# A change to a kernel

A Trainium2 kernel in raw Bass. Each change is traced through the code before it is run; then its result is given, and at the end why.

## The inputs

From the reference program:

~~~python
kernel_name = 'mk_gnn_resnorm_d2_gnn_r8_3687d6'
~~~

The reference program's inputs, by name, type and shape:

~~~text
x: float32 [12500, 64]
src: int32 [200000]
dst: int32 [200000]
edge_attr_64: float32 [200000, 64]
edge_weight: float32 [200000]
L1_gnn_WQ: float32 [64, 64]
L1_gnn_bQ: float32 [64]
L1_gnn_WK: float32 [64, 64]
L1_gnn_bK: float32 [64]
L1_gnn_WE: float32 [64, 64]
L1_gnn_bE: float32 [64]
L1_gnn_WV: float32 [64, 64]
L1_gnn_bV: float32 [64]
~~~

## The kernel

This version passes the check below. Parts that the changes do not touch are left out, as marked.

~~~python
import math
from contextlib import ExitStack
import concourse.bass as bass
from concourse import mybir
F32 = mybir.dt.float32
BF16 = mybir.dt.bfloat16
I32 = mybir.dt.int32
U32 = mybir.dt.uint32
ALU = mybir.AluOpType
ACT = mybir.ActivationFunctionType
AX = mybir.AxisListType.X
P = 128
STEPS = 10
ALPHA = 0.1
EPS = 1e-5
HEADS = 8
GT = 4
GE = GT * P
CG = 4
CT = CG * GT
CE = CG * GE
NB = 10
ROUND = 12582912.0
TILES = 1568
PAIRS = TILES // 2
RUN = 8
DENSE_TILES = 992
DENSE_COLS = 5120
GROUP = 1024
FIRST_COLS = 128
TPI = 6
SLOTS = 15
ROWS = 6
DENSE_ITERS = 94
AGG = 16 * P
STREAMS = 4
CHUNKS = [(19, 0), (16, 2), (36, 1), (36, 1), (36, 1), (35, 1), (35, 1), (35, 1)]
LOAD_ROUNDS = (5, 5, 3)
HB = 4
FAR = 17
LN_BLOCKS = 14
KVQ_BLOCKS = 7
EDGE_BUFS = 6
KV_BUFS = 4
BASE_TURNS = 24
PUT_BUFS = 3
ARENA = 29696
class Chain:
    def __init__(self, eng, sem, base=0):
        self.eng, self.sem, self.base, self.n = eng, sem, base, 0
    def __call__(self, ins):
        self.n += 1
        ins.then_inc(self.sem, 1)
        self.eng.wait_ge(self.sem, self.base + self.n)
def general(nc, ctx, sem, x, src, dst, edge_attr, edge_weight, WQ, bQ, WK, bK, WE, bE, WV, bV, out):
    N, D = x.shape
    E = src.shape[0]
    DH = D // HEADS
    NJ = -(-N // P // (2 * NB)) * 2 * NB
    NP = N // NJ
    assert NP * NJ == N and NP <= P
    assert NJ % (2 * NB) == 0 and D == 64 and DH * HEADS == D
    NT = P * NJ
    NCH = -(-E // CE)
    assert NCH % 2 == 0
    PAIRS = NCH // 2
    EP = NCH * CE
    NQ = EP // GE
    QB = -(-NQ // P)
    NT_TILES = NQ * GT
    WRAP = 2 * CG
    NODE_PAIRS = NJ // (2 * NB)
    NODE_BLOCKS = 2 * NODE_PAIRS
    ALL_PARTS = [(0, 5), (5, STEPS - 6), (STEPS - 1, 1)]
    assert all(n * PAIRS * 16 * CT < 65536 for _, n in ALL_PARTS)
    ZERO_ROW = EP
    QF = E // GE
    REST = E - QF * GE
    node_rows = nc.dram_tensor("any_node_rows", [NT, D], F32).ap()
    edge_rows = nc.dram_tensor("edge_rows", [EP + P, D], F32).ap()
    same_rows = nc.dram_tensor("same_rows", [(NQ + WRAP) * GE], BF16).ap()
    attr_rows = nc.dram_tensor("attr_rows", [EP, D], F32).ap()
    kv_rows = nc.dram_tensor("any_kv_rows", [NT, 2 * D], F32).ap()
    q_starts = nc.dram_tensor("q_starts", [EP + NT, D], F32).ap()
    node_rows_v = node_rows.rearrange("(p j) f -> p (j f)", j=NJ)
    kv_rows_v = kv_rows.rearrange("(p j) f -> p j f", j=NJ)
    def by_group(rows):
        return rows[0:rows.shape[0] - P, :].rearrange("(g p u) f -> p g (u f)", p=P, u=GT)
    attr_rows_v = attr_rows.rearrange("(g p u) f -> p g u f", p=P, u=GT)
    q_starts_v = q_starts[0:EP, :].rearrange("(g p u) f -> p g u f", p=P, u=GT)
    def sb(name, shape, dt=F32):
        return ctx.enter_context(nc.sbuf_tensor("any_" + name, shape, dt))
# ... lines 93 to 140 left out
    HOT = 2 * P + 3 * NJ
    HB = 4
    HOT_ITERS = NT_TILES // (8 * HB)
# ... lines 144 to 152 left out
    x1_ps_all = ctx.enter_context(nc.psum_tensor("any_banks", [P, 8, GE], F32))
    fwd, back, proj = x1_ps_all[:, 0:4, :], x1_ps_all[:, 4:6, :], x1_ps_all[:, 6:8, :]
    x1T_ps = x1_ps_all[:, 5:8, :].rearrange("p b e -> p (b e)")
    def kvq_ps(r):
        return x1_ps_all[:, r, :]
# ... lines 158 to 181 left out
    class EdgeSems:
        def __init__(self, name, parts):
            def one(what):
                return sem(f"{what}_{name}")
            def pair(what):
                return [sem(f"{what}_{name}{b}") for b in range(2)]
# ... lines 188 to 203 left out
    S_ALL = EdgeSems("all", len(ALL_PARTS))
    S_ATT = EdgeSems("att", 1)
# ... lines 206 to 225 left out
    def wait_count(eng, sem, count):
        eng.wait_ge(sem, count)
        eng.sem_inc(passed, 1)
    FREE_G = 2 * CG
    FREE_F = 2
    FREE_B = 2
    PG = 2 * CG
    def att_group(i, idx):
        idx_pair, in_pair = idx // PG, idx % PG
        return (i + idx_pair if idx_pair else i), in_pair // CG, in_pair % CG
    def att_pairs(eng, pair):
        pair(0, True, False)
        with eng.Fori(1, PAIRS - 1) as i:
            pair(i, False, False)
        pair(PAIRS - 1, False, True)
    def run_sp(sp):
# ... lines 242 to 266 left out
        def zero_ends(S, F):
            rows, half = edge_rows, P // 2
            end = rows.shape[0] - P
            for b in range(2):
                sp.dma_start(rows[end + b * half:end + (b + 1) * half, :], zeros[0:half, 0:D]).then_inc(S.rows_stored[b], 16)
        def load_same(S, b, at):
            rows = P if S is S_ATT else D
            sp.dma_start(same[0:rows, b, :], same_rows[at].partition_broadcast(rows)).then_inc(S.same_ready[b], 16)
        def edge_chunk(S, F, q, i, b):
            c = q * 2 + b
            sp.wait_ge(S.scan_done, c * CG + CG + FREE_F)
            load_same(S, b, bass.ds(i * (2 * CE) + (2 * F + b + 2) * CE, CE))
            sp.wait_ge(S.out_copied, c * CG + CG + FREE_B)
            sp.dma_start(by_group(edge_rows)[:, bass.ds(i * (2 * CG) + b * CG, CG), :],
                         rows_out[:, b, :, :].rearrange("p (g u) f -> p g (u f)", u=GT)).then_inc(S.rows_stored[b], 16)
        def first_marks(S, F):
            sp.dma_start(same_rows[NQ * GE:(NQ + WRAP) * GE].rearrange("(p i) -> p i", i=GE),
                         same_rows[F * 2 * CE:(F + 1) * 2 * CE].rearrange("(p i) -> p i", i=GE)).then_inc(S.restarted, 16)
            sp.wait_ge(S.restarted, 16)
            sp.dma_start(same_rows[NQ * GE:NQ * GE + 1].rearrange("(p i) -> p i", i=1), zeros[0:1, 0:1].bitcast(BF16)[:, 0:1]).then_inc(S.restarted, 16)
            sp.wait_ge(S.restarted, 32)
            for b in range(2):
                load_same(S, b, slice((NQ + b * CG) * GE, (NQ + (b + 1) * CG) * GE))
        def store_steps(S, F, parts):
            n_pairs = PAIRS - F
            first_marks(S, F)
# ... lines 293 to 307 left out
            for b in range(2):
                sp.wait_ge(S.same_ready[b], 16 * (1 + STEPS * n_pairs))
        store_steps(S_ALL, 0, ALL_PARTS)
        with sp.Fori(0, NODE_PAIRS) as j:
# ... lines 312 to 322 left out
        def load_attr(b, at):
            for grp in range(CG):
                for a, of in enumerate((attr_rows_v, q_starts_v)):
                    sp.dma_start(attr_in[:, b, grp * GT:(grp + 1) * GT, a * D:(a + 1) * D],
                                 of[:, at(grp), :, :].rearrange("p g u f -> p (g u) f")).then_inc(attr_loaded[b], 16)
        for b in range(2):
            load_attr(b, lambda grp: slice(b * CG + grp, b * CG + grp + 1))
        def attr_load(i, b):
            sp.wait_ge(attrT_done, (i * 2 + b + 1) * CG + 2)
            load_attr(b, lambda grp: bass.ds(i * (2 * CG) + (b + 2) * CG + grp, 1))
# ... lines 333 to 344 left out
    def run_pool(pool):
# ... lines 346 to 358 left out
        def gather_ends(S, k, F):
            for b in range(2):
                wait_count(pool, S.rows_stored[b], (k + 1) * (16 * (PAIRS - F)) + 16)
            with pool.Fori(0, NODE_PAIRS) as j:
                for b in range(2):
                    n = (k * NODE_PAIRS + j) * 2 + b
                    wait_count(pool, S.end_staged, n + 1)
                    wait_count(pool, S.node_done, n + 1)
                    for t in range(NB):
                        g.indirect_dma_start(out=ends_in[:, b, t, :], out_offset=None, in_=edge_rows,
                                             in_offset=bass.IndirectOffsetOnAxis(ap=end_st[:, b, t:t + 1].bitcast(U32), axis=0)).then_inc(S.ends_gathered[b], 16)
        def gather_steps(S, F, parts):
            n_pairs = PAIRS - F
            for part, (k0, n_steps) in enumerate(parts):
# ... lines 373 to 403 left out
    def run_act(act):
# ... lines 405 to 426 left out
        def copy_out(S, q, b, g):
            G = (q * 2 + b) * CG + g
            act.wait_ge(S.back_done, G + 1 + FREE_G)
            nc.scalar.activation(rows_out[:, b, g * GT:(g + 1) * GT, :], back[:, g % 2, 0:GT * D].rearrange("p (t f) -> p t f", f=D), ACT.Copy).then_inc(S.out_copied, 1)
        def scale_steps(S, F, parts):
            n_pairs = PAIRS - F
            act.sem_inc(S.scaled_done, FREE_G)
# ... lines 434 to 437 left out
                    def pair(i):
                        q = k * n_pairs + i
                        for b in range(2):
                            act.wait_ge(S.gathered[part][b], (kk * n_pairs + i + 1) * (16 * CT))
                            act.wait_ge(S.fwd_done, (q * 2 + b) * CG + CG)
                            for g in range(CG):
                                for t in range(g * GT, (g + 1) * GT):
                                    last = nc.scalar.activation(scaled[:, b, t, :], rows_in[:, b, t, :], ACT.Copy, scale=w_st[:, b, t:t + 1])
                                last.then_inc(S.scaled_done, 1)
                            act.wait_ge(S.rows_stored[b], q * 16 + 16)
                            for g in range(CG):
                                copy_out(S, q, b, g)
# ... lines 450 to 460 left out
        def attr_copy(q, b, g):
            G = (q * 2 + b) * CG + g
            act.wait_ge(attrT_done, G + 1 + 2)
            act.wait_ge(eproj_done, G + 1)
            nc.scalar.activation(attrT[0:D, g % 2, :].rearrange("p (u e) -> p u e", u=GT),
                                 fwd[0:D, g % 2, :].rearrange("p (e u) -> p u e", u=GT), ACT.Copy).then_inc(attrT_copied, 1)
        def copy_att(q, b, g):
            if g == 0:
                act.wait_ge(S_ATT.rows_stored[b], q * 16 + 16)
            copy_out(S_ATT, q, b, g)
        def att_scores(i, first, last):
            for g in range(PG):
                act.wait_ge(clipped, i * PG + g + 1)
                nc.scalar.activation(score[:, g % 2, :, :], score[:, g % 2, :, :], ACT.Exp).then_inc(exp_done, 1)
                if not (first and g < 2):
                    copy_att(*att_group(i, g - 2))
                if not (last and g + 2 >= PG):
                    attr_copy(*att_group(i, g + 2))
# ... lines 479 to 486 left out
    def run_dve(dve):
# ... lines 488 to 521 left out
        def one_hots(i, n):
            dve.wait_ge(hots_used, i * 8 + n + 1)
            at = bass.ds(i * (8 * HB) + n * HB, HB)
            for digit, c, size, iota in ((dst_lo, P + NJ, NJ, iota_j), (src_lo, 2 * P + 2 * NJ, NJ, iota_j),
                                         (dst_hi, 0, P, iota_p), (src_hi, P + 2 * NJ, P, iota_p)):
                last = v.tensor_tensor(hots[:, n % 2, :, c:c + size], iota[:, 0:size].unsqueeze(1).broadcast_to([P, HB, size]),
                                       digit[:, at].unsqueeze(2).broadcast_to([P, HB, size]), ALU.is_equal)
            last.then_inc(hots_plain, 1)
# ... lines 530 to 571 left out
        def stage(S, b, at):
            v.tensor_copy(src_st[:, b, :], src_idx[:, at])
            v.tensor_copy(w_st[:, b, :], w_p[:, at]).then_inc(S.staged, 1)
        def stage_first(S, F):
            start = Chain(dve, S.vec_first)
            W, f = WRAP * GT, F * 2 * CT
            for a in (src_idx, w_p):
                last = v.tensor_copy(a[:, NT_TILES:NT_TILES + W], a[:, f:f + W])
            start(last)
            for b in range(2):
                stage(S, b, slice(f + b * CT, f + (b + 1) * CT))
                v.tensor_copy(end_st[:, b, :], end_idx[:, b * NB:(b + 1) * NB]).then_inc(S.end_staged, 1)
            dve.sem_inc(S.scan_done, FREE_F)
            dve.sem_inc(S.node_done, 2)
        def scan(S, q, b, g, bank):
            G = (q * 2 + b) * CG + g
            dve.wait_ge(S.fwd_done, G + 1 + FREE_G)
            dve.wait_ge(S.back_done, G + 1)
            if g == 0:
                dve.wait_ge(S.same_ready[b], (q + 1) * 16)
                before = sums[0:D, 1 - b, CE - 1:CE]
            else:
                before = sums[0:D, b, g * GE - 1:g * GE]
            dve.wait_ge(S.scan_done, G + FREE_F)
            v.tensor_tensor_scan(sums[0:D, b, g * GE:(g + 1) * GE], same[0:D, b, g * GE:(g + 1) * GE],
                                 bank, before, ALU.mult, ALU.add).then_inc(S.scan_done, 1)
        def sum_steps(S, F, parts):
            n_pairs = PAIRS - F
            per_block = 4
            stage_first(S, F)
            for k0, n_steps in parts:
                final = k0 == STEPS - 1
                with dve.Fori(0, n_steps) as kk:
# ... lines 605 to 610 left out
                    with dve.Fori(0, NODE_PAIRS) as j:
                        for b in range(2):
# ... lines 613 to 630 left out
                            v.tensor_copy(end_st[:, b, :], end_idx[:, bass.ds((j * 2 + b + 2) * NB, NB)]).then_inc(S.end_staged, 1)
            dve.wait_ge(S.node_stored, STEPS * (16 * NODE_BLOCKS) + 16)
        sum_steps(S_ALL, 0, ALL_PARTS)
        norm = Chain(dve, vec_ln)
        def layernorm(o, s, t, nth):
            s3, t3, o3 = (z[:, :].rearrange("p (j f) -> p j f", f=D) for z in (s, t, o))
            norm(v.tensor_reduce(stat[:, 0, :], s3, AX, ALU.add))
            norm(v.tensor_scalar(stat[:, 0, :], stat[:, 0, :], 1.0 / D, None, ALU.mult))
            norm(v.tensor_tensor(s3, s3, stat[:, 0, :].unsqueeze(2).broadcast_to([P, NJ, D]), ALU.subtract))
            norm(v.tensor_tensor(t3, s3, s3, ALU.mult))
            norm(v.tensor_reduce(stat[:, 1, :], t3, AX, ALU.add))
            norm(v.tensor_scalar(stat[:, 1, :], stat[:, 1, :], 1.0 / D, EPS, ALU.mult, ALU.add))
            dve.sem_inc(root_in, 1)
            dve.wait_ge(root_done, nth)
            norm(v.reciprocal(stat[:, 1, :], stat[:, 0, :]))
            norm(v.tensor_tensor(o3, s3, stat[:, 1, :].unsqueeze(2).broadcast_to([P, NJ, D]), ALU.mult))
# ... lines 647 to 665 left out
        def spread_queries(q, b, g):
            G = (q * 2 + b) * CG + g
            if g == 0:
                dve.wait_ge(S_ATT.same_ready[b], (q + 1) * 16)
                before = sums[D:2 * D, 1 - b, CE - 1:CE]
            else:
                before = sums[D:2 * D, b, g * GE - 1:g * GE]
            dve.wait_ge(attrT_done, G + 1 + 2)
            dve.wait_ge(q_scanned, G + 1)
            v.tensor_tensor_scan(sums[D:2 * D, b, g * GE:(g + 1) * GE], same[D:2 * D, b, g * GE:(g + 1) * GE],
                                 fwd[D:2 * D, g % 2, :], before, ALU.mult, ALU.add).then_inc(q_scanned, 1)
        EC = 6
# ... lines 678 to 707 left out
        def scan_messages(q, b, g):
            scan(S_ATT, q, b, g, fwd[0:D, 2 + g % 2, :])
# ... lines 710 to 721 left out
    def run_pe(pe):
        for S in (S_ALL, S_ATT):
# ... lines 724 to 752 left out
        nc.tensor.matmul(back[:, 0, 0:2 * NJ], zeros[:, 0:P], zeros[:, 0:2 * NJ], start=False, stop=True)
        nc.tensor.matmul(back[:, 1, 0:NJ], zeros[:, 0:P], zeros[:, 0:NJ], start=False, stop=True).then_inc(counted, 1)
        pe.wait_ge(totals_ready, 1)
        nc.tensor.matmul(proj[:, 0, 0:1], lower[:, :], first[:, 0:1], start=True, stop=True).then_inc(offsets_ready, 1)
        def turn_back(S, q, b, g):
            G = (q * 2 + b) * CG + g
            wait_count(pe, S.scan_done, G + 1 + FREE_F)
            wait_count(pe, S.out_copied, G + 1)
            for u in range(GT):
                last = nc.tensor.transpose(back[:, g % 2, u * D:(u + 1) * D], sums[0:D, b, g * GE + u:(g + 1) * GE:GT], ident[0:D, 0:D])
            last.then_inc(S.back_done, 1)
        def turn_steps(S, F, parts):
            n_pairs = PAIRS - F
            for k0, n_steps in parts:
                with pe.Fori(0, n_steps) as kk:
                    k = kk + k0
                    def pair(i):
                        q = k * n_pairs + i
                        for b in range(2):
                            for g in range(CG):
                                G = (q * 2 + b) * CG + g
# ... lines 774 to 798 left out
        def turn_attr(q, b, g):
            if g == 0:
                wait_count(pe, attr_loaded[b], (q + 1) * (2 * CG * 16))
            for u in range(GT):
                last = nc.tensor.transpose(fwd[:, g % 2, u::GT], attr_in[:, b, g * GT + u, :], ident[:, :])
            last.then_inc(attrT_done, 1)
        def project(q, b, g):
            G = (q * 2 + b) * CG + g
            wait_count(pe, attrT_copied, G + 1)
            for u in range(GT):
                nc.tensor.matmul(proj[:, g % 2, u * D:(u + 1) * D], attrT[:, g % 2, u * P:(u + 1) * P], w_e[:, :], start=True, stop=True)
            wait_count(pe, q_scanned, G + 2)
            for u in range(GT):
                last = nc.tensor.transpose(proj[:, g % 2, (GT + u) * D:(GT + u + 1) * D],
                                           sums[D:2 * D, b, g * GE + u:(g + 1) * GE:GT], ident[D:2 * D, D:2 * D])
            last.then_inc(eproj_done, 1)
        def turn_message(q, b, g):
            wait_count(pe, kv_used, (q * 2 + b) * CG + g + 1 + FREE_G)
            for u in range(GT):
                last = nc.tensor.transpose(fwd[0:D, 2 + g % 2, u::GT], msg[:, g, u, :], ident[:, :])
            last.then_inc(S_ATT.fwd_done, 1)
        def att_products(i, first, last):
            for g in range(PG):
                if not (first and g < 1):
                    turn_message(*att_group(i, g - 1))
                if not (first and g < 2):
                    turn_back(S_ATT, *att_group(i, g - 2))
                if not (last and g + 2 >= PG):
                    turn_attr(*att_group(i, g + 2))
                if not (last and g + 1 >= PG):
                    project(*att_group(i, g + 1))
# ... lines 830 to 840 left out
        at = (s + RUN / 2) * 2 * P / E
# ... lines 842 to 868 left out
def pieces(lo, hi, size):
    at = lo
    while at < hi:
        n = min(hi - at, size - at % size)
        yield at - lo, at % size, n
        at += n
def fast(nc, ctx, sem, flag, early, x, src, dst, edge_attr, edge_weight, WQ, bQ, WK, bK, WE, bE, WV, bV, out):
    N, D = x.shape
    E = src.shape[0]
    DH = D // HEADS
    assert D == 64 and DH * HEADS == D
    NB = -(-N // P)
    NT = NB * P
    LAST = N - (NB - 1) * P
    NQ = TILES // 4
    QB = -(-NQ // P)
    QF = E // GE
    REST = E - QF * GE
    FULL = (QB - 1) * P
    assert TILES * P >= E and 0 < REST < GE and QF >= FULL
    RUNS = window_starts(E, N, NT - P)
    BASE = [first + slope * r for _, n, first, slope in RUNS for r in range(n)]
    assert len(BASE) == PAIRS and all(a <= b <= a + P for a, b in zip(BASE, BASE[1:])) and BASE[-1] + P >= NT
    assert BASE[DENSE_TILES // 2 - 1] + P <= DENSE_COLS
    GROUPS = -(-DENSE_COLS // GROUP)
    WIDTH = [min(GROUP, DENSE_COLS - g * GROUP) for g in range(GROUPS)]
    ITERS = (TILES - DENSE_TILES) // TPI
    UNITS = NB * GROUPS
    DENSE_BLOCKS = DENSE_COLS // P
    assert DENSE_BLOCKS * P == DENSE_COLS and WIDTH[-1] > 512
    GROUP_BLOCKS = [range(8 * g, min(8 * g + 8, DENSE_BLOCKS)) for g in range(GROUPS)]
    FIRST_BLOCK = BASE[DENSE_TILES // 2] // P
    LATE = DENSE_BLOCKS - FIRST_BLOCK
    assert GROUP_BLOCKS[-1][0] <= FIRST_BLOCK < DENSE_BLOCKS
    assert ITERS * TPI == TILES - DENSE_TILES and ITERS % 2 == 0 and DENSE_TILES % 2 == 0
    node_rows = [nc.dram_tensor(f"node_rows{h}", [NT, D], F32).ap() for h in range(2)]
    kv_rows = nc.dram_tensor("kv_rows", [NT, 2 * D], F32).ap()
    q_rows = nc.dram_tensor("q_rows", [NT, D], F32).ap()
    key_rows = nc.dram_tensor("key_rows", [TILES * P], F32).ap()
    dense = nc.dram_tensor("dense", [(GROUPS * NT + 1) * GROUP, 1], F32).ap()
    dense_v = dense.rearrange("(r c) o -> r (c o)", c=GROUP)
    def sb(name, shape, dt=F32):
        return ctx.enter_context(nc.sbuf_tensor(name, shape, dt))
# ... lines 912 to 917 left out
    halves = sb("halves", [P, D])
    iota_f = sb("iota_f", [P, P])
    earlier = sb("earlier", [P, P])
# ... lines 921 to 934 left out
    banks = ctx.enter_context(nc.psum_tensor("banks", [P, 8, 512], F32))
    class Carver:
        def __init__(self):
            self.at = 0
        def __call__(self, *shape, dt=F32):
            n = math.prod(shape)
            z = arena[:, self.at:self.at + n]
            self.at += n
            assert self.at <= ARENA
            z = z if dt == F32 else z.bitcast(dt)
            if len(shape) == 1:
                return z
            names = "abcd"[:len(shape)]
            return z.rearrange(f"p ({' '.join(names)}) -> p {' '.join(names)}", **dict(zip(names[1:], shape[1:])))
# ... lines 949 to 954 left out
    ROW = max(n + 2 * near for near, n in enumerate(LOAD_ROUNDS)) * P
# ... lines 956 to 980 left out
    agg = carve(AGG)
# ... lines 982 to 1006 left out
    carve.at = edges_end
# ... lines 1008 to 1035 left out
    scattered = sem("scattered")
    window_added = sem("window_added")
    window_read = sem("window_read")
    turned = sem("turned")
    sum_copied = sem("sum_copied")
    sum_turned = sem("sum_turned")
    sum_read = sem("sum_read")
    updated = sem("updated")
    step_vec = sem("step_vec")
# ... lines 1045 to 1074 left out
    def windows(first_pair, n, per):
        win, off = [], []
        for i in range(n):
            b = BASE[first_pair + i * per:first_pair + (i + 1) * per]
            win.append((b[0], min(b[-1] + P, NT) - b[0]))
            off.append([z - b[0] for z in b])
            assert b[-1] + P - b[0] <= 256
        return win, off
    def finished(win, first_block):
        done, b = [[] for _ in win], first_block
        for i in range(len(win)):
            upto = win[i + 1][0] if i + 1 < len(win) else NT
            while b < NB and (b + 1) * P <= upto:
                done[i].append(b)
                b += 1
            assert len(done[i]) <= 4
        assert b == NB
        return done
    WIN, OFF = windows(DENSE_TILES // 2, ITERS, TPI // 2)
    DONE = finished(WIN, FIRST_BLOCK)
    ATT = TILES // 8
    A_WIN, A_OFF = windows(0, ATT, 4)
    A_DONE = finished(A_WIN, 0)
    LAST_BLOCKS = list(GROUP_BLOCKS[-1])
    BLOCK_AT = [b for b in range(NB) if b not in LAST_BLOCKS] + LAST_BLOCKS
    UNIT = [(g, j) for g in range(GROUPS) for j in BLOCK_AT]
    UNIT_AT = [n * DENSE_ITERS // UNITS for n in range(UNITS)]
    GROUP_AT = {UNIT_AT[(g + 1) * NB - 1] + 1: g for g in range(GROUPS)}
    UPDATES = []
    for i in range(ITERS + 2):
        if i >= 2:
            late = [b for b in DONE[i - 2] if b >= DENSE_BLOCKS]
            if late:
                UPDATES.append(("tail", i, late))
        if i in GROUP_AT:
            UPDATES.append(("dense", i, GROUP_AT[i]))
    assert max(GROUP_AT) < ITERS + 2
    UPDATED_AT = {}
    for n, (kind, i, what) in enumerate(UPDATES):
        for b in (what if kind == "tail" else GROUP_BLOCKS[what]):
            UPDATED_AT[b] = n
    assert len(UPDATED_AT) == NB
    ROUNDS = DENSE_TILES // STREAMS
    ROUND_OF = [(c, i) for c, (n, near) in enumerate(CHUNKS) for i in range(n)]
    CHUNK_AT = [STREAMS * sum(n for n, near in CHUNKS[:c]) for c in range(len(CHUNKS))]
    assert len(ROUND_OF) == ROUNDS and all(n >= FAR + 2 for n, near in CHUNKS if not near)
    LOADS = [(c, i, min(LOAD_ROUNDS[near], n - i)) for c, (n, near) in enumerate(CHUNKS) for i in range(0, n, LOAD_ROUNDS[near])]
    LOAD_OF = [(n, i) for n, (c, first, m) in enumerate(LOADS) for i in range(m)]
    HOT_BATCHES = TILES // HB
    def round_tiles(r):
        c, i = ROUND_OF[r]
        return [CHUNK_AT[c] + s * CHUNKS[c][0] + i for s in range(STREAMS)]
    def hots_upto(rnd):
        return (rnd + 1) * HOT_BATCHES // ROUNDS
    def att_buf(a):
        return dst_end if a == ATT - 1 else dst_in[:, a % EDGE_BUFS, :]
    def flag_sp(sp):
        sp.wait_ge(pads_set, 1)
        for a, nat in ((dst, dst_nat), (src, src_nat), (edge_weight, w_nat)):
            done = w_loaded if a is edge_weight else nat_loaded
            sp.dma_start(nat[:, 0:QB - 1, :], a[0:FULL * GE].rearrange("(r p i) -> p r i", p=P, i=GE)).then_inc(done, 16)
            sp.dma_start(nat[0:QF - FULL, QB - 1, :], a[FULL * GE:QF * GE].rearrange("(p i) -> p i", i=GE)).then_inc(done, 16)
            sp.dma_start(nat[QF - FULL:QF - FULL + 1, QB - 1, 0:REST], a[QF * GE:E].rearrange("(p i) -> p i", p=1)).then_inc(done, 16)
        sp.wait_ge(blank_set, 1)
        sp.dma_start(dense_v[0:1, :], blank[0:1, :]).then_inc(early.first_cleared, 16)
        clear(sp, 0, 0, FIRST_COLS).then_inc(early.first_cleared, 16)
    def clear(sp, g, c0, c1):
        at = 1 + g * NT
        return sp.dma_start(dense_v[at:at + NT, c0:c1].rearrange("(j p) c -> p j c", p=P), blank[:, c0:c1].unsqueeze(1).broadcast_to([P, NB, c1 - c0]))
    def run_sp(sp):
        sp.wait_ge(rows_loaded[0], 32)
        for g in range(GROUPS):
            clear(sp, g, 0 if g else FIRST_COLS, WIDTH[g]).then_inc(dense_cleared[g], 16)
        for to, of in ((w_kvq[0:D, 0:D], WK), (w_kvq[0:D, D:2 * D], WV), (w_kvq[0:D, 2 * D:3 * D], WQ)):
            sp.dma_start(to, of).then_inc(tables, 16)
# ... lines 1150 to 1162 left out
        sp.wait_ge(hots_used, HOT_BATCHES)
        for k in range(STEPS):
            for m in range(UNITS):
                n = k * UNITS + m
# ... lines 1167 to 1206 left out
    def flag_pool(pool):
# ... lines 1208 to 1217 left out
        for at, n, first, slope in RUNS:
            last = pool.iota(base_v[:, at:at + n, :], pattern=[[slope, n], [0, 2]], base=first, channel_multiplier=0, allow_small_or_imprecise_dtypes=True)
        last.then_inc(consts, 1)
        pool.wait_ge(consts, 3)
        pool.affine_select(out=halves[:, :], in_=halves[:, :], compare_op=ALU.not_equal, fill=1.0, base=0, pattern=[[-1, D]], channel_multiplier=1).then_inc(consts, 1)
        pool.wait_ge(consts, 4)
        pool.affine_select(out=halves[:, :], in_=halves[:, :], compare_op=ALU.not_equal, fill=1.0, base=-D, pattern=[[-1, D]], channel_multiplier=1).then_inc(consts, 1)
    def run_pool(pool):
        gp = nc.gpsimd
# ... lines 1227 to 1248 left out
        for k in range(STEPS):
            pool.wait_ge(node_stored, 16 * (1 + k * len(UPDATES)))
            for i in range(ITERS):
                n = k * ITERS + i
# ... lines 1253 to 1259 left out
        for at, n, first, slope in RUNS:
# ... lines 1261 to 1271 left out
    def flag_act(act):
        pass
    def run_act(act):
# ... lines 1275 to 1278 left out
        def load_rows(n):
            c, i, m = LOADS[n]
            size, near = CHUNKS[c]
            at = (CHUNK_AT[c] + i - near) * P
            for a, of in enumerate((key_rows, edge_weight)):
                rows = of[at:at + size * STREAMS * P].rearrange("(s e) -> s e", s=STREAMS)[:, 0:(m + 2 * near) * P]
                act.dma_start(row_in[n % 2][a][:, :, 0:(m + 2 * near) * P], rows.partition_broadcast(P)).then_inc(rows_loaded[n % 2], 16)
# ... lines 1286 to 1307 left out
        for k in range(STEPS):
            to, u_new = node_rows[(k + 1) % 2], u_of[(k + 1) % 2]
            copied = 0
            for n, (kind, i, what) in enumerate(UPDATES):
# ... lines 1312 to 1319 left out
                if k + 1 == STEPS:
                    continue
                act.wait_ge(updated, k * len(UPDATES) + n + 1)
                blocks = GROUP_BLOCKS[what] if kind == "dense" else what
                j0, m = blocks[0], len(blocks)
# ... lines 1325 to 1332 left out
        def copy_attr(a):
            act.wait_ge(attr_turned, a + 1)
            if a >= 2:
                act.wait_ge(qe_made, a - 1)
            nc.scalar.activation(attrT[:, a % 2, :], banks[:, 4, :], ACT.Copy).then_inc(attr_copied, 1)
        def set_bias(a):
            nc.scalar.activation(banks[:, 2 + a % 2, :], e_bias[:, :, :].rearrange("p t f -> p (t f)"), ACT.Copy).then_inc(bias_set, 1)
# ... lines 1340 to 1367 left out
    Y_AFTER = [[] for _ in range(ATT + 2)]
# ... lines 1369 to 1372 left out
    def exp_ps(a):
        at = P + 8 * BASE_TURNS + a % 2 * 8 * HEADS
        return banks[:, 7, at:at + 8 * HEADS].rearrange("p (t h) -> p t h", h=HEADS)
    def by_node(z, j0, j1):
        return z[:, j0 * D:j1 * D].rearrange("p (j f) -> p j f", f=D)
    def spread(z, n):
        return z.unsqueeze(2).broadcast_to([P, n, D])
# ... lines 1380 to 1422 left out
    def run_dve(dve, linked):
# ... lines 1424 to 1461 left out
        def hots(n):
            if n >= 2:
                dve.wait_ge(hots_used, n - 1)
            at = slice(n * HB, (n + 1) * HB)
            def is_digit(to, digit, size):
                return v.tensor_tensor(to, iota_f[:, 0:size].unsqueeze(1).broadcast_to([P, HB, size]), digit[:, at].unsqueeze(2).broadcast_to([P, HB, size]), ALU.is_equal)
            is_digit(hot_hi[:, n % 2], src_hi, NB)
            is_digit(hot_lo[:, n % 2], src_lo, P)
            is_digit(hot_dst[:, n % 2], dst_lo, P).then_inc(hots_made, 1)
        made = 0
        for rnd in range(ROUNDS):
# ... lines 1473 to 1478 left out
            if not near:
                e = slice(at * P, (at + 1) * P)
                for s, t in enumerate(round_tiles(rnd)):
                    v.scalar_tensor_tensor(junk[:, s, 0:P], keys[:, s, e], key[:, t:t + 1], weights[:, s, e], ALU.is_equal, ALU.mult, accum_out=add_w[:, t:t + 1])
                    last = v.scalar_tensor_tensor(junk[:, s, P:2 * P], keys[:, s, e], key[:, t:t + 1], earlier[:, :], ALU.is_equal, ALU.mult, accum_out=repeats[:, s:s + 1])
# ... lines 1484 to 1491 left out
                vec(v.tensor_tensor(idx, idx, elsewhere, ALU.bitwise_or))
            else:
                m = 1 + near + max(0, i + 1 + near - size)
                e = slice(at * P, (at + m) * P)
                for s, t in enumerate(round_tiles(rnd)):
                    last = v.scalar_tensor_tensor(junk[:, s, 0:m * P], keys[:, s, e], key[:, t:t + 1], weights[:, s, e], ALU.is_equal, ALU.mult, accum_out=add_w[:, t:t + 1])
                last.then_inc(rows_done, 1)
# ... lines 1499 to 1512 left out
        fin(v.tensor_scalar(inv_in9[:, :], deg[:, 1, :], 0.0, 1.0 - ALPHA, ALU.is_gt, ALU.mult))
        fin(v.tensor_scalar(deg[:, :, :], deg[:, :, :], 1e-30, None, ALU.max))
        dve.sem_inc(roots_in, 1)
        dve.wait_ge(roots_out, 1)
# ... lines 1517 to 1522 left out
        fin(v.tensor_tensor(inv_out[:, :], inv_out[:, :], root[:, 0, :], ALU.mult))
        dve.wait_ge(x_loaded, 32)
        v.tensor_copy(out_scale[:, :], inv_out[:, :])
        v.tensor_copy(banks[:, 7, 0:P], iota_f[:, :])
        fin(v.tensor_tensor(by_node(u_sb, 0, NB), by_node(x_sb, 0, NB), spread(inv_out[:, :], NB), ALU.mult))
        dve.sem_inc(node_init, 1)
        iota_ps = banks[:, 7, 0:P]
        def hot_windows(n):
            k, i = divmod(n, ITERS)
            for s in range(TPI):
                t = DENSE_TILES + i * TPI + s
                last = v.tensor_scalar(hot[:, n % 2, s, :], iota_ps, rel[:, t:t + 1], w_tab[:, t:t + 1], ALU.is_equal, ALU.mult)
            last.then_inc(hot_made, 1)
        def add_window(k, i):
            n = k * ITERS + i
            win = banks[:, 5 + i % 2, :]
            first, size = WIN[i]
            old = WIN[i - 1][0] + WIN[i - 1][1] if i else first
            dve.wait_ge(scattered, n + 1)
            if n:
                dve.wait_ge(window_added, n)
            if i == 0 and first % P:
                for o, at, m in pieces(first - first % P, first, AGG):
                    v.memset(agg[:, at:at + m], 0.0)
            for o, at, m in pieces(first, old, AGG):
                last = v.tensor_tensor(agg[:, at:at + m], win[:, o:o + m], agg[:, at:at + m], ALU.add)
            for o, at, m in pieces(old, first + size, AGG):
                last = v.tensor_copy(agg[:, at:at + m], win[:, old - first + o:old - first + o + m])
            last.then_inc(window_added, 1)
        step = Chain(dve, step_vec, fin.n)
        def update(k, part, j0, m):
            u3, new3 = by_node(u_of[k % 2], j0, j0 + m), by_node(u_of[(k + 1) % 2], j0, j0 + m)
            x3 = by_node(x_sb, j0, j0 + m)
            i3, o3 = spread(inv_in9[:, j0:j0 + m], m), spread(out_scale[:, j0:j0 + m], m)
            step(v.tensor_tensor(part, part, u3, ALU.add))
            step(v.tensor_tensor(part, part, i3, ALU.mult))
            step(v.scalar_tensor_tensor(part, x3, ALPHA, part, ALU.mult, ALU.add))
            return v.tensor_tensor(new3, part, o3, ALU.mult)
        hot_windows(0)
        for k in range(STEPS):
            if k == STEPS - 1:
                v.memset(out_scale[:, :], 1.0)
            for i in range(ITERS + 2):
                n = k * ITERS + i
                if i + 1 < ITERS:
                    hot_windows(n + 1)
                elif i == ITERS and k + 1 < STEPS:
                    hot_windows(n)
                if i < ITERS:
                    add_window(k, i)
                done = DONE[i - 2] if i >= 2 else []
                if done:
                    dve.wait_ge(turned, sum(1 for z in DONE if z) * k + sum(1 for z in DONE[:i - 1] if z))
                    parts = banks[:, 5 + i % 2, 256:512].rearrange("p (j f) -> p j f", f=D)
                    late = [b for b in done if b < DENSE_BLOCKS]
                    if late:
                        step(v.tensor_copy(carry[:, late[0] - FIRST_BLOCK:late[-1] + 1 - FIRST_BLOCK, :], parts[:, 0:len(late), :]))
                    if len(late) < len(done):
                        last = update(k, parts[:, len(late):len(done), :], done[len(late)], len(done) - len(late))
                        last.then_inc(updated, 1)
                        dve.wait_ge(updated, k * len(UPDATES) + UPDATED_AT[done[-1]] + 1)
                if i < ITERS:
                    dve.wait_ge(window_added, n + 1)
                dve.sem_inc(window_read, 1)
                if i in GROUP_AT:
                    g = GROUP_AT[i]
                    dve.wait_ge(sum_turned, k * GROUPS + g + 1)
                    j0, m = GROUP_BLOCKS[g][0], len(GROUP_BLOCKS[g])
                    part = banks[:, (k * GROUPS + g) % 2, 0:m * D].rearrange("p (j f) -> p j f", f=D)
                    if g == GROUPS - 1:
                        step(v.tensor_tensor(part[:, FIRST_BLOCK - j0:m, :], part[:, FIRST_BLOCK - j0:m, :], carry[:, :, :], ALU.add))
                    last = update(k, part, j0, m)
                    last.then_inc(updated, 1)
                    dve.wait_ge(updated, k * len(UPDATES) + UPDATED_AT[j0] + 1)
                    dve.sem_inc(sum_read, 1)
        dve.wait_ge(node_stored, 16 * (1 + (STEPS - 1) * len(UPDATES)))
        dve.sem_inc(steps_done, 1)
        norm = Chain(dve, ln_vec)
        def layernorm(y3, s3, nth):
            m = LN_BLOCKS
            norm(v.tensor_reduce(stat[:, 0, :], s3, AX, ALU.add))
            norm(v.tensor_scalar(stat[:, 0, :], stat[:, 0, :], 1.0 / D, None, ALU.mult))
            norm(v.tensor_tensor(s3, s3, spread(stat[:, 0, :], m), ALU.subtract))
            norm(v.tensor_tensor(ln_tmp, s3, s3, ALU.mult))
            norm(v.tensor_reduce(stat[:, 1, :], ln_tmp, AX, ALU.add))
            norm(v.tensor_scalar(stat[:, 1, :], stat[:, 1, :], 1.0 / D, EPS, ALU.mult, ALU.add))
            dve.sem_inc(ln_in, 1)
            dve.wait_ge(ln_root, nth)
            norm(v.reciprocal(stat[:, 1, :], stat[:, 0, :]))
            norm(v.tensor_tensor(y3, s3, spread(stat[:, 1, :], m), ALU.mult))
# ... lines 1613 to 1641 left out
        def scores(a):
            k3, s3 = kv_in[:, a % KV_BUFS, :, 0:D], score[:, a % 2, :, :]
            dve.wait_ge(kv_gathered[a % KV_BUFS], 128 * (a // KV_BUFS + 1))
            dve.wait_ge(qe_made, a + 1)
            edge(v.tensor_tensor(prod, k3, banks[:, a % 2, :].rearrange("p (t f) -> p t f", f=D), ALU.mult))
            edge(v.tensor_tensor(prod, prod, banks[:, 2 + a % 2, :].rearrange("p (t f) -> p t f", f=D), ALU.mult))
            edge(v.tensor_reduce(s3, prod.rearrange("p t (h d) -> p t h d", d=DH), AX, ALU.add))
            edge(v.tensor_scalar(s3, s3, isd, 5.0, ALU.mult, ALU.min))
            edge(v.tensor_scalar(s3, s3, -5.0, None, ALU.max))
            dve.sem_inc(clipped, 1)
        def add_messages(a):
            win = banks[:, 5 + a % 2, :]
            first, size = A_WIN[a]
            old = A_WIN[a - 1][0] + A_WIN[a - 1][1] if a else first
            dve.wait_ge(att_scattered, a + 1)
            if a:
                dve.wait_ge(att_added, a)
            for o, at, m in pieces(first, old, AGG):
                last = v.tensor_tensor(agg[:, at:at + m], win[:, o:o + m], agg[:, at:at + m], ALU.add)
            for o, at, m in pieces(old, first + size, AGG):
                last = v.tensor_copy(agg[:, at:at + m], win[:, old - first + o:old - first + o + m])
            last.then_inc(att_added, 1)
        def finish(a):
            done = A_DONE[a - 2] if a >= 2 else []
            if a < ATT:
                dve.wait_ge(att_added, a + 1)
            if done:
                if a >= ATT:
                    dve.wait_ge(att_scattered, a + 1)
                j0, m = done[0], len(done)
                parts = banks[:, 5 + a % 2, 256:256 + m * D].rearrange("p (j f) -> p j f", f=D)
                edge(v.tensor_tensor(by_node(u_sb, j0, j0 + m), parts, by_node(x_sb, j0, j0 + m), ALU.add))
            dve.sem_inc(att_read, 1)
            for c in Y_AFTER[a]:
# ... lines 1676 to 1695 left out
    def flag_pe(pe):
# ... lines 1697 to 1710 left out
        pe.wait_ge(bad_counted, 1)
        nc.tensor.matmul(banks[0:1, 4, 0:1], bad[:, 5:6], ones[:, 0:1], start=True, stop=True).then_inc(bad_summed, 1)
    def run_pe(pe):
        mm = nc.tensor.matmul
        pe.wait_ge(consts, 5)
        mm(banks[:, 4, 0:NB], blank[:, 0:P], blank[:, 0:NB], start=True, stop=False, skip_group_check=True)
        mm(banks[:, 5, 0:NB + 2], blank[:, 0:P], blank[:, 0:NB + 2], start=True, stop=False, skip_group_check=True)
        for n in range(HOT_BATCHES):
            pe.wait_ge(hots_scaled, n + 1)
            for t in range(HB):
                col = n * HB + t
                b0 = BASE[col // 2] // P
                end = col == TILES - 1
                mm(banks[:, 4, 0:NB], hot_lo[:, n % 2, t, :], hot_hw[:, n % 2, t, :], start=False, stop=end, skip_group_check=True)
                last = mm(banks[:, 5, b0:b0 + 2], hot_dst[:, n % 2, t, :], block_w[:, col, :], start=False, stop=end, skip_group_check=True)
            last.then_inc(hots_used, 1)
        asked = [0]
        def node_ready(k, b):
            if k == 0:
                if not asked[0]:
                    pe.wait_ge(node_init, 1)
                    asked[0] = 1
                return
            count = (k - 1) * len(UPDATES) + UPDATED_AT[b] + 1
            if count > asked[0]:
                pe.wait_ge(updated, count)
                asked[0] = count
        for k in range(STEPS):
            m = 0
            turns = 0
            for i in range(ITERS + 2):
                n = k * ITERS + i
                while m < UNITS and UNIT_AT[m] == i:
                    u, (g, j) = k * UNITS + m, UNIT[m]
                    nth = k * GROUPS + g
                    node_ready(k, j)
                    if m % NB == 0 and nth >= 2:
                        pe.wait_ge(sum_read, nth - 1)
                    pe.wait_ge(unit_loaded[u % SLOTS], 16 * (u // SLOTS + 1))
                    for h in range(2):
                        c = min(512, WIDTH[g] - h * 512)
                        last = mm(banks[h * D:(h + 1) * D, nth % 2, 0:c], u_of[k % 2][:, j * D:(j + 1) * D], ring[:, u % SLOTS, h * 512:h * 512 + c],
                                  start=m % NB == 0, stop=m % NB == NB - 1, tile_position=(0, h * D), skip_group_check=True)
                    last.then_inc(unit_used, 1)
                    m += 1
                free = k * (ITERS + 2) + i - 1
                if free > 0:
                    pe.wait_ge(window_read, free)
                win = banks[:, 5 + i % 2, :]
                if i >= 2 and DONE[i - 2]:
                    pe.wait_ge(window_added, k * ITERS + i - 1)
                    for c, b in enumerate(DONE[i - 2]):
                        at = b * P % AGG
                        last = mm(win[:, 256 + c * D:256 + (c + 1) * D], agg[:, at:at + P], halves[:, :], start=True, stop=True, skip_group_check=True)
                    last.then_inc(turned, 1)
                if i < ITERS:
                    pe.wait_ge(hot_made, n + 1)
                    pe.wait_ge(gathered[n % ROWS], 16 * TPI * (n // ROWS + 1))
                    for s in range(TPI):
                        h, o = s % 2, OFF[i][s // 2]
                        last = mm(win[h * D:(h + 1) * D, o:o + P], rows_in[:, n % ROWS, s, :], hot[:, n % 2, s, :],
                                  start=s < 2, stop=s >= TPI - 2, tile_position=(0, h * D), skip_group_check=True)
                    last.then_inc(scattered, 1)
                if i in GROUP_AT:
                    g = GROUP_AT[i]
                    nth = k * GROUPS + g
                    pe.wait_ge(sum_copied, nth + 1)
                    for c in range(4):
                        n_h = 2 if 512 + c * P < WIDTH[g] else 1
                        to = banks[:, nth % 2, :].rearrange("p (h c f) -> p c h f", h=2, c=4)[:, c, 0:n_h]
                        last = nc.tensor.transpose(to, dense_sum[0:n_h * D, nth % 2, c * P:(c + 1) * P], ident[0:n_h * D, 0:n_h * D])
# ... lines 1782 to 1784 left out
        for n in range(NB // KVQ_BLOCKS):
# ... lines 1786 to 1796 left out
            for c in range(KVQ_BLOCKS):
                last = mm(banks[:, 4 + c // 2, c % 2 * 3 * D:(c % 2 + 1) * 3 * D], x1T[0:D + 1, n % 2, c * P:(c + 1) * P], w_kvq[:, :], start=True, stop=True)
            last.then_inc(kvq_made, 1)
        pe.wait_ge(kvq_copied, NB // KVQ_BLOCKS)
        def turn_attr(a):
            pe.wait_ge(attr_loaded[a % EDGE_BUFS], 16 * (a // EDGE_BUFS + 1) + (16 if a == ATT - 1 else 0))
            if a:
                pe.wait_ge(attr_copied, a)
            for r in range(4):
                last = nc.tensor.transpose(banks[:, 4, r * P:(r + 1) * P], attr_in[:, a % EDGE_BUFS, 2 * r:2 * r + 2, :].rearrange("p t f -> p (t f)"), ident[:, :])
            last.then_inc(attr_turned, 1)
        def project(a):
            q_ps, e_ps = banks[:, a % 2, :], banks[:, 2 + a % 2, :]
            pe.wait_ge(attr_copied, a + 1)
            if a < 2:
                mm(e_ps, ones[0:1, :], e_bias[0:1, :, :].rearrange("p t f -> p (t f)"), start=True, stop=False, skip_group_check=True)
            else:
                pe.wait_ge(bias_set, a - 1)
            for r in range(4):
                mm(e_ps[:, r * P:(r + 1) * P], attrT[:, a % 2, r * P:(r + 1) * P], w_e2[:, :], start=False, stop=True, skip_group_check=True)
            pe.wait_ge(pick_made, 2 * a + 2)
            for s in range(8):
                last = mm(q_ps[:, s * D:(s + 1) * D], pick[:, a % 2, s * P:(s + 1) * P], q_in[:, a % EDGE_BUFS, s // 2, :], start=True, stop=True, skip_group_check=True)
            last.then_inc(qe_made, 1)
        turn_attr(0)
        turn_attr(1)
        project(0)
        for a in range(ATT + 2):
# ... lines 1825 to 1828 left out
            if a >= 2:
                pe.wait_ge(att_read, a - 1)
            win = banks[:, 5 + a % 2, :]
            last = None
            for c, b in enumerate(A_DONE[a - 2] if a >= 2 else []):
                if c == 0:
                    pe.wait_ge(att_added, a - 1)
                at = b * P % AGG
                last = mm(win[:, 256 + c * D:256 + (c + 1) * D], agg[:, at:at + P], halves[:, :], start=True, stop=True, skip_group_check=True)
            if a < ATT:
                pe.wait_ge(msg_made, a + 1)
# ... lines 1840 to 1848 left out
def build(nc, x, src, dst, edge_attr, edge_weight, WQ, bQ, WK, bK, WE, bE, WV, bV, out):
    args = (x, src, dst, edge_attr, edge_weight, WQ, bQ, WK, bK, WE, bE, WV, bV, out)
    with ExitStack() as ctx:
        def sem(name):
            return ctx.enter_context(nc.semaphore(name))
        flag = ctx.enter_context(nc.sbuf_tensor("flag", [1, 1], I32))
        early = EarlySems(sem)
        with ExitStack() as way:
            any_sp, any_pool, any_act, any_dve, any_pe = general(nc, way, lambda name: way.enter_context(nc.semaphore("any_" + name)), *args)
        with ExitStack() as way:
            (flag_sp, flag_pool, flag_act, flag_dve, flag_pe), (run_sp, run_pool, run_act, run_dve, run_pe) = fast(
                nc, way, lambda name: way.enter_context(nc.semaphore(name)), flag, early, *args)
        block = ctx.enter_context(nc.Block())
        def all_early(eng):
            eng.wait_ge(early.consts, 5)
            eng.wait_ge(early.first_cleared, 32)
        def choose(eng):
            way = eng.alloc_register(f"way_{eng.engine.name}")
            eng.wait_ge(early.flag_ready, 1)
            eng.reg_load(way, flag[0:1, 0:1])
            return way
        @block.sync
        def _(sp):
            flag_sp(sp)
            way = choose(sp)
            with sp.If_eq(way, 0):
                run_sp(sp)
            with sp.Else():
                all_early(sp)
                any_sp(sp)
        @block.gpsimd
        def _(pool):
            flag_pool(pool)
            way = choose(pool)
            with pool.If_eq(way, 0):
                run_pool(pool)
            with pool.Else():
                all_early(pool)
                any_pool(pool)
        @block.scalar
        def _(act):
            flag_act(act)
            way = choose(act)
            with act.If_eq(way, 0):
                run_act(act)
            with act.Else():
                all_early(act)
                any_act(act)
        @block.vector
        def _(dve):
            linked = flag_dve(dve)
            way = choose(dve)
            with dve.If_eq(way, 0):
                run_dve(dve, linked)
            with dve.Else():
                all_early(dve)
                any_dve(dve)
        @block.tensor
        def _(pe):
            flag_pe(pe)
            way = choose(pe)
            with pe.If_eq(way, 0):
                run_pe(pe)
            with pe.Else():
                all_early(pe)
                any_pe(pe)
_INS = ['x', 'src', 'dst', 'edge_attr_64', 'edge_weight', 'L1_gnn_WQ', 'L1_gnn_bQ', 'L1_gnn_WK', 'L1_gnn_bK',
        'L1_gnn_WE', 'L1_gnn_bE', 'L1_gnn_WV', 'L1_gnn_bV']
_OUTS = [((12500, 64), 'float32')]
def kernel(**inputs):
# ... lines 1919 to 1924 left out
    for name in _INS:
        a = _np.ascontiguousarray(inputs[name])
        arrays[f"in_{name}_dram"] = a
        args.append(nc.dram_tensor(f"in_{name}_dram", a.shape, _mybir.dt.from_np(a.dtype), kind="ExternalInput").ap())
    for i, (shape, dtype) in enumerate(_OUTS):
        dt = _mybir.dt.from_np(_np.dtype(dtype))
        args.append(nc.dram_tensor(f"out_{i}_dram", shape, dt, kind="ExternalOutput").ap())
# ... lines 1932 to 1936 left out
~~~

## The check

Each version is built for the chip and then run in the instruction-level simulator with its race detector on. The run must end, and the outputs must be finite and agree with the reference within bounds. A version can fail by a data race, a semaphore race, a deadlock, NaN or inf, wrong values, a read of memory that it has not written, or a refusal by the build. The simulator fills memory that was never written with NaN and refuses most reads of bytes that still belong to an earlier tile.

## Change 1, to the kernel above

~~~diff
--- before.py
+++ after.py
@@ -1092,6 +1092,15 @@
         return done
     WIN, OFF = windows(DENSE_TILES // 2, ITERS, TPI // 2)
     DONE = finished(WIN, FIRST_BLOCK)
+    LOOPS = ITERS + 1
+    DUE = [[] for _ in range(LOOPS)]
+    DUE_UPTO = [0] * LOOPS
+    for i, blocks in enumerate(DONE):
+        at = i + 2 if i < ITERS - 3 else ITERS - 1 if i < ITERS - 1 else ITERS
+        DUE[at] += blocks
+        DUE_UPTO[at] = i + 1
+    assert all(len(z) <= 4 for z in DUE)
+    DUE_STAGES = sum(1 for z in DUE if z)
     ATT = TILES // 8
     A_WIN, A_OFF = windows(0, ATT, 4)
     A_DONE = finished(A_WIN, 0)
@@ -1101,14 +1110,13 @@
     UNIT_AT = [n * DENSE_ITERS // UNITS for n in range(UNITS)]
     GROUP_AT = {UNIT_AT[(g + 1) * NB - 1] + 1: g for g in range(GROUPS)}
     UPDATES = []
-    for i in range(ITERS + 2):
-        if i >= 2:
-            late = [b for b in DONE[i - 2] if b >= DENSE_BLOCKS]
-            if late:
-                UPDATES.append(("tail", i, late))
+    for i in range(LOOPS):
+        late = [b for b in DUE[i] if b >= DENSE_BLOCKS]
+        if late:
+            UPDATES.append(("tail", i, late))
         if i in GROUP_AT:
             UPDATES.append(("dense", i, GROUP_AT[i]))
-    assert max(GROUP_AT) < ITERS + 2
+    assert max(GROUP_AT) < LOOPS
     UPDATED_AT = {}
     for n, (kind, i, what) in enumerate(UPDATES):
         for b in (what if kind == "tail" else GROUP_BLOCKS[what]):
@@ -1535,7 +1543,7 @@
             last.then_inc(hot_made, 1)
         def add_window(k, i):
             n = k * ITERS + i
-            win = banks[:, 5 + i % 2, :]
+            win = banks[:, 5 + (k * LOOPS + i) % 2, :]
             first, size = WIN[i]
             old = WIN[i - 1][0] + WIN[i - 1][1] if i else first
             dve.wait_ge(scattered, n + 1)
@@ -1562,18 +1570,14 @@
         for k in range(STEPS):
             if k == STEPS - 1:
                 v.memset(out_scale[:, :], 1.0)
-            for i in range(ITERS + 2):
+            for i in range(LOOPS):
                 n = k * ITERS + i
-                if i + 1 < ITERS:
+                if i + 1 < ITERS or i == ITERS - 1 and k + 1 < STEPS:
                     hot_windows(n + 1)
-                elif i == ITERS and k + 1 < STEPS:
-                    hot_windows(n)
-                if i < ITERS:
-                    add_window(k, i)
-                done = DONE[i - 2] if i >= 2 else []
+                done = DUE[i]
                 if done:
-                    dve.wait_ge(turned, sum(1 for z in DONE if z) * k + sum(1 for z in DONE[:i - 1] if z))
-                    parts = banks[:, 5 + i % 2, 256:512].rearrange("p (j f) -> p j f", f=D)
+                    dve.wait_ge(turned, DUE_STAGES * k + sum(1 for z in DUE[:i + 1] if z))
+                    parts = banks[:, 3 + (k * LOOPS + i) % 2, 0:256].rearrange("p (j f) -> p j f", f=D)
                     late = [b for b in done if b < DENSE_BLOCKS]
                     if late:
                         step(v.tensor_copy(carry[:, late[0] - FIRST_BLOCK:late[-1] + 1 - FIRST_BLOCK, :], parts[:, 0:len(late), :]))
@@ -1582,6 +1586,7 @@
                         last.then_inc(updated, 1)
                         dve.wait_ge(updated, k * len(UPDATES) + UPDATED_AT[done[-1]] + 1)
                 if i < ITERS:
+                    add_window(k, i)
                     dve.wait_ge(window_added, n + 1)
                 dve.sem_inc(window_read, 1)
                 if i in GROUP_AT:
@@ -1738,7 +1743,7 @@
         for k in range(STEPS):
             m = 0
             turns = 0
-            for i in range(ITERS + 2):
+            for i in range(LOOPS):
                 n = k * ITERS + i
                 while m < UNITS and UNIT_AT[m] == i:
                     u, (g, j) = k * UNITS + m, UNIT[m]
@@ -1753,15 +1758,15 @@
                                   start=m % NB == 0, stop=m % NB == NB - 1, tile_position=(0, h * D), skip_group_check=True)
                     last.then_inc(unit_used, 1)
                     m += 1
-                free = k * (ITERS + 2) + i - 1
+                free = k * LOOPS + i - 1
                 if free > 0:
                     pe.wait_ge(window_read, free)
-                win = banks[:, 5 + i % 2, :]
-                if i >= 2 and DONE[i - 2]:
-                    pe.wait_ge(window_added, k * ITERS + i - 1)
-                    for c, b in enumerate(DONE[i - 2]):
+                win = banks[:, 5 + (k * LOOPS + i) % 2, :]
+                if DUE[i]:
+                    pe.wait_ge(window_added, k * ITERS + DUE_UPTO[i])
+                    for c, b in enumerate(DUE[i]):
                         at = b * P % AGG
-                        last = mm(win[:, 256 + c * D:256 + (c + 1) * D], agg[:, at:at + P], halves[:, :], start=True, stop=True, skip_group_check=True)
+                        last = mm(banks[:, 3 + (k * LOOPS + i) % 2, c * D:(c + 1) * D], agg[:, at:at + P], halves[:, :], start=True, stop=True, skip_group_check=True)
                     last.then_inc(turned, 1)
                 if i < ITERS:
                     pe.wait_ge(hot_made, n + 1)
~~~

### Trace

1. Hunks in order.
- Hunk 1 adds `LOOPS`, `DUE`, `DUE_UPTO`, `DUE_STAGES` and an assert of at most 4 blocks per stage.
- Hunk 2 builds `UPDATES` from `DUE[i]` over `range(LOOPS)`; it touches `updated` counts and `UPDATED_AT`.
- Hunk 3: `add_window` reads bank `5 + (k * LOOPS + i) % 2`.
- Hunk 4: the DVE loop runs `LOOPS` trips; the last `hot_windows` moves; the `turned` count changes; `parts` moves to bank `3 + parity`, columns 0:256; `late`, `carry`.
- Hunk 5: `add_window` moves behind the update.
- Hunks 6 and 7: the PE loop runs `LOOPS` trips; `window_read` count uses `LOOPS`; the turn waits on `window_added` by `DUE_UPTO` and writes bank `3 + parity`.

2. Numbers. ITERS = (1568 − 992)/6 = 96, LOOPS = 97, NB = 98, NT = 12544, GROUPS = 5, UNITS = 490. `GROUP_AT` keys are 19, 38, 57, 76, 94, all below 97. DONE[i] for i ≤ 92 goes to DUE[i+2] with DUE_UPTO = i+1. DONE[93] and DONE[94] go to DUE[95], DUE_UPTO[95] = 95. DONE[95] goes to DUE[96], DUE_UPTO[96] = 96.

3. Does the assert on `DUE` hold? Only DUE[95] is a merge. `window_starts` is partly left out, so BASE is unknown. Blocks from FIRST_BLOCK (32 to 39) to 97 are about 60 over 96 windows, roughly 80 columns of advance per window. Two windows then finish one or two blocks. The asserted bound `b[-1] + P - b[0] <= 256` and steps of at most P limit one window's advance to 256 columns, so two windows finish at most 4 blocks. Merged lists are consecutive blocks, as `update(k, ..., done[len(late)], ...)` needs. `UPDATED_AT` still covers all 98 blocks.

4. Deadlock on the turn's wait? PE at trip i waits `window_added >= k*96 + DUE_UPTO[i]`.
- Trip 2: count 1, from add_window(0), which needs `scattered >= 1` from PE trip 0.
- Trip 95: count k*96+95, from add_window(94) in DVE trip 94. That trip first waits for `turned` of trip 94 and `scattered` of trip 94, both issued by PE earlier. `sum_turned` for GROUP_AT 94 comes from PE trip 94 as well.
- Trip 96: count k*96+96, from add_window(95), which needs scatter 95, issued in PE trip 95.
DVE's wait `DUE_STAGES*k + sum(... DUE[:i+1])` equals the number of `turned` increments through PE trip i, one per nonempty stage. No cycle forms here.

5. `hot_windows` move. At i = 95, k < 9, `hot_windows(n+1)` has n+1 = (k+1)*96, giving divmod (k+1, 0), buffer `hot[:, 0]`. The last reader of that buffer is scatter 94 (n even). DVE trip 94 ran `dve.wait_ge(scattered, n + 1)` in add_window(94) before trip 95 starts, so the overwrite is ordered. In a middle trip i, hot_windows(n+1) overwrites the buffer of scatter n−1, awaited in trip i−1. One increment of `hot_made` per n remains, 960 in all. At i = 96 neither condition holds, so nothing is made twice.

6. Window bank 5/6. Let T = k*97 + i. Both engines use parity T % 2. PE at T waits `window_read >= T − 1`, which means DVE has finished the window and `parts` work of trips 0 to T−2. DVE increments once per trip, after `dve.wait_ge(window_added, n + 1)`. So the read of the bank at T−2 is complete before the scatter at T. Step boundary: T = 97 (k=1, i=0) uses bank 6; trip 95 used bank 6 and trip 96 used none; the wait for 96 covers trip 95. DVE at T−1 reads the other bank.

7. Written-bits in the window bank. The scatter has `start=s < 2`, one per partition half. The Trainium skill, PSUM — Partial Sum Buffer, states that such a matmul clears the bits of the whole bank on the quadrants written, so later offsets overwrite where clear and add where set. The removed turn in this bank was not needed for that. Columns 0:size read by `add_window` are covered by offsets o to o+128 with steps of at most P.

8. Banks 3/4, the new access. PE writes bank 3 + T%2, columns c*64 to (c+1)*64, with `start=True, stop=True`; the data of earlier columns survives a later start. DVE reads `parts[:, 0:len(done)]` only, after `turned`. The DVE's in-place fp32 writes to `part` at T are closed by `step` waits and `dve.wait_ge(updated, ...)` before `window_read` is incremented, and PE's next write of that bank at T+2 waits for T+1. While PE writes at T+1 it uses the other bank. Dense sums use banks 0/1, iota bank 7. Each DVE instruction has one PSUM tensor input, except `part, part` output aliasing, which is a write.

9. Earlier use of bank 4: the degree sums `mm(banks[:, 4, 0:NB], ...)`. Their reader is left out. PE trip 0 runs `node_ready(0, j)`, waiting on `node_init`, which DVE raises after the `fin` chain on `deg` and `inv_out`; the first turn comes at trip 2 or later. Later users (`kvq`, `turn_attr`, `project`) sit behind the layernorm stage; their waits are partly left out, and DVE reaches `steps_done` only after all its `updated` waits. Whether lines 1312 to 1319 (ACT copy to `dense_sum`) or 1782 to 1784 touch banks 3/4 is not printed; the printed transposes use banks 0/1.

10. `agg` ring. PE turn at trip i reads blocks finished by window i−2 (up to i−1 at trips 95, 96), wholly below WIN[i−1][0] or WIN[95][0]. DVE writes of those blocks are covered by the `window_added` wait. A concurrent add_window(i−1) writes from WIN[i−1][0] up. At trip 95, block ends are at most WIN[95][0], and add_window(95) starts there. Wrap at 2048 columns is many trips away and held by `turned`. Step boundary: add_window(k+1, 0) writes near FIRST_BLOCK*128 mod 2048, possibly aliasing blocks 96/97 at 0 to 256 (block 32 maps to 0). DONE[95] is nonempty, since the last block finishes at `upto = NT`, so DVE waits on `turned` at trip 96 before it. Closed by that wait.

11. `carry` is written in early trips and read at trip 94 for g = 4, both on DVE under `step`. `UPDATES` order (tail, then dense, per i) equals the DVE order. ACT and POOL printed lines use `len(UPDATES)`, which follows. `u_new` blocks read by PE in step k+1 wait through `node_ready`.

12. Exactness of waits: `add_window` waits `window_added >= n`; update before add changes no count. `updated` increments are each awaited before the next.

13. Weighing. No printed line gives a fault. The riskiest new access is the PE write to bank 3 + T%2 against DVE's read and write two trips earlier, closed by `pe.wait_ge(window_read, free)`. A residual risk lies in unprinted lines. The version is expected to pass.

Verdict before the run: it passes the check (chance of passing: 84 in 100).

### Result

The version passed the check. It also gave the right result on a Trainium2 chip.

## Why change 1 passed

A near version failed with a data race:

~~~text
PsumBankConflict: PSUM bank conflict (core 0): DVE READ(banks) and the earlier PE WRITE(banks) both use PSUM bank 5, partitions 0-31, and nothing orders them: the earlier instruction is PE instruction #3237 and engine DVE is only synchronized with PE instructions through #3232.
Prior Instruction I-79499 :  PE Matmult out=[dt.float32@banks_set+2602:[[4096, 64], [1, 128]]] in=[dt.float32@arena_set+20224:[[29696, 128], [1, 128]], dt.float32@arena_set+18432:[[29696, 128], [1, 64]]] start_tensor_calc=False stop_tensor_calc=True tile_size=(128, 64) tile_position=(0, 0) 
[cut]
~~~

From that version to this one:

~~~diff
--- before.py
+++ after.py
@@ -1578,5 +1578,5 @@
                 if done:
                     dve.wait_ge(turned, DUE_STAGES * k + sum(1 for z in DUE[:i + 1] if z))
-                    parts = banks[:, 5 + (k * LOOPS + i) % 2, 256:512].rearrange("p (j f) -> p j f", f=D)
+                    parts = banks[:, 3 + (k * LOOPS + i) % 2, 0:256].rearrange("p (j f) -> p j f", f=D)
                     late = [b for b in done if b < DENSE_BLOCKS]
                     if late:
@@ -1767,5 +1767,5 @@
                     for c, b in enumerate(DUE[i]):
                         at = b * P % AGG
-                        last = mm(win[:, 256 + c * D:256 + (c + 1) * D], agg[:, at:at + P], halves[:, :], start=True, stop=True, skip_group_check=True)
+                        last = mm(banks[:, 3 + (k * LOOPS + i) % 2, c * D:(c + 1) * D], agg[:, at:at + P], halves[:, :], start=True, stop=True, skip_group_check=True)
                     last.then_inc(turned, 1)
                 if i < ITERS:
~~~

The weak point is the reordered DVE trip. `add_window(k, i)` now comes after the update, so DVE touches `parts` having waited only on `turned`. PE increments `turned` after the turn matmuls, then issues the trip's six scatter matmuls into `win`. In the kernel before the change, `parts` shared that bank but `dve.wait_ge(scattered, n + 1)` in `add_window` came first and protected it.

This version holds because turn and `parts` moved to `banks[:, 3 + (k * LOOPS + i) % 2, ...]`, which no scatter writes. Reuse two trips later is closed by `pe.wait_ge(window_read, free)`.

The near version kept `parts` in columns 256:512 of the window bank. Its message names a PE write at offset 2602, column 42 of bank 5 (2560), with start false, stop true and tile position (0, 0), which fits scatter s = 4. It is #3237, five instructions after #3232, which is likely the turn that raised `turned`. The DVE instruction is cut from the message, but the read is of `parts`: the loop's other DVE reader of that bank, `add_window`, first waits on `scattered`, and `parts` is the only DVE access that the diff moves.

The rule comes from the Trainium skill, PSUM — Partial Sum Buffer, and agrees with the message: two engines on one bank and quadrant collide even at disjoint columns. The near version on a chip: not run.

The trace in hindsight. Step 8 decided it by placing `parts` in banks 3/4, but the trace never set the reordered update against the same trip's scatter. That is the risk the near version exposes; step 13 ranked the two-trip reuse first instead.

Step 10 is false for trip 96: "wholly below WIN[i−1][0] or WIN[95][0]". The blocks of DONE[95] end above WIN[95][0], up to NT = 12544. They are safe through the `window_added` wait for k*96+96, given in step 4.

Step 3 estimated BASE, which is left out. Step 9 rested on left-out users of banks 3/4. The pass settles both doubts for these inputs.

To carry over. When a DVE access to PSUM moves ahead of a call that held a wait on PE, list the matmuls PE issues after the increment still awaited and before PE's next wait that covers that DVE access, and check that none writes the same bank and quadrant, whatever the columns.
